# A change to a kernel

A Trainium2 kernel in Tile for eight cores. Each change is traced through the code before it is run; then its result is given, and at the end why.

## The inputs

From the reference program:

~~~python
kernel_name = 'mk_flamingo_gated_d1_seqx_r8_f89165'
~~~

The reference program's inputs, by name, type and shape, before any split over the cores:

~~~text
x: bfloat16 [4, 256, 128]
ctx_1024: bfloat16 [4, 512, 128]
g_xattn: bfloat16 [1]
g_ffn: bfloat16 [1]
L0_xattn_ln_g: bfloat16 [128]
L0_xattn_ln_b: bfloat16 [128]
L0_xattn_cln_g: bfloat16 [128]
L0_xattn_cln_b: bfloat16 [128]
L0_xattn_Wq: bfloat16 [128, 1024]
L0_xattn_Wkv: bfloat16 [128, 128]
L0_xattn_Wo: bfloat16 [1024, 128]
L0_xattn_Wff1: bfloat16 [128, 1024]
L0_xattn_Wff2: bfloat16 [512, 128]
L0_ffn_gate_w: bfloat16 [8, 128]
L0_ffn_correction_bias: bfloat16 [8]
L0_ffn_Wg: bfloat16 [8, 128, 64]
L0_ffn_Wu: bfloat16 [8, 128, 64]
L0_ffn_Wd: bfloat16 [8, 64, 128]
L0_ffn_Wg_s: bfloat16 [128, 64]
L0_ffn_Wu_s: bfloat16 [128, 64]
L0_ffn_Wd_s: bfloat16 [64, 128]
~~~

## The kernel

This version passes the check below.

~~~python
import concourse.tile as tile
from concourse import mybir, bass
F32 = mybir.dt.float32
F16 = mybir.dt.float16
BF = mybir.dt.bfloat16
AF = mybir.ActivationFunctionType
ALU = mybir.AluOpType
ET = mybir.EngineType
EPS = 1e-5
PAD = -1e30
DROP = -3e38
def input_shard_spec():
    return {
        "x": (("core_a", "core_b"), "hbm", None),
        "ctx_1024": (("core_a", "core_b"), None, None),
    }
def kernel(tc, ins, outs):
    nc = tc.nc
    P = 128
    V, A, G, PE = nc.vector, nc.scalar, nc.gpsimd, nc.tensor
    ins = {k: h[tuple(slice(None) for _ in h.shape)] for k, h in ins.items()}
    with tc.sbuf_pool(name="sb", bufs=1) as sb, tc.psum_pool(name="ps", bufs=1) as ps:
        def T(shape, dt, name):
            return sb.tile(shape, dt, name=name)
        def row(n):
            return ins[n].unsqueeze(0)
        with tc.manual_schedule(engines={ET.PE, ET.Activation, ET.DVE, ET.Pool, ET.SP}):
            def load(t, src):
                nc.sync.dma_start(out=t, in_=src)
            x = T([P, 128], BF, "x")
            load(x[:], ins["x"][0])
            ctx = T([P, 4, 128], BF, "ctx")
            ctxv = ins["ctx_1024"][0].rearrange("(p a) c -> p a c", a=4)
            load(ctx[:, 0:2, :], ctxv[:, 0:2, :])
            load(ctx[:, 2:4, :], ctxv[:, 2:4, :])
            wq = T([P, 1024], BF, "wq")
            load(wq[:], ins["L0_xattn_Wq"][:, :])
            gxr = T([2, P], BF, "gxr")
            load(gxr[0:1, :], row("L0_xattn_ln_g"))
            load(gxr[1:2, :], row("L0_xattn_ln_b"))
            gcr = T([2, P], BF, "gcr")
            load(gcr[0:1, :], row("L0_xattn_cln_g"))
            load(gcr[1:2, :], row("L0_xattn_cln_b"))
            wkv = T([P, 128], BF, "wkv")
            load(wkv[:], ins["L0_xattn_Wkv"][:, :])
            wff1 = T([P, 1024], BF, "wff1")
            load(wff1[:], ins["L0_xattn_Wff1"][:, :])
            misc = T([1, 10], BF, "misc")
            load(misc[:, 0:1], row("g_xattn"))
            load(misc[:, 1:2], row("g_ffn"))
            load(misc[:, 2:10], row("L0_ffn_correction_bias"))
            gw = T([8, 128], BF, "gw")
            load(gw[:], ins["L0_ffn_gate_w"][:, :])
            wob = T([P, 8, 128], BF, "wob")
            load(wob[:], ins["L0_xattn_Wo"].rearrange("(j p) c -> p j c", j=8))
            wff2 = T([P, 4, 128], BF, "wff2")
            load(wff2[:], ins["L0_xattn_Wff2"].rearrange("(p a) c -> p a c", a=4))
            wg = T([P, 8, 64], BF, "wg")
            load(wg[:], ins["L0_ffn_Wg"].rearrange("e h i -> h e i"))
            wu = T([P, 8, 64], BF, "wu")
            load(wu[:], ins["L0_ffn_Wu"].rearrange("e h i -> h e i"))
            wsh = T([P, 2, 64], BF, "wsh")
            load(wsh[:, 0, :], ins["L0_ffn_Wg_s"][:, :])
            load(wsh[:, 1, :], ins["L0_ffn_Wu_s"][:, :])
            wd = T([P, 4, 128], BF, "wd")
            load(wd[:], ins["L0_ffn_Wd"].rearrange("e i h -> (e i) h").rearrange("(p a) h -> p a h", a=4))
            wds = T([64, 128], BF, "wds")
            load(wds[:], ins["L0_ffn_Wd_s"][:, :])
            zero = T([P, 512], BF, "zero")
            V.memset(zero[:], 0.0)
            mhalf = T([P, 8], F32, "mhalf")
            V.memset(mhalf[:], -0.5)
            dum = T([P, 1], F32, "dum")
            A.activation(dum[:], mhalf[:, 0:1], AF.Exp)
            ident32 = T([P, P], F32, "ident32")
            G.memset(ident32[:], 1.0)
            G.affine_select(ident32[:], ident32[:], pattern=[[1, P]], compare_op=ALU.is_equal, fill=0.0, base=0, channel_multiplier=-1)
            ident = T([P, P], BF, "ident")
            V.tensor_copy(ident[:], ident32[:])
            ident16 = T([P, P], F16, "ident16")
            V.tensor_copy(ident16[:], ident32[:])
            ones1 = T([1, P], BF, "ones1")
            V.memset(ones1[:], 1.0)
            v1 = T([P, 4, 65], F16, "v1")
            V.memset(v1[:, :, 64:65], 1.0)
            def dummy(d_p, n, cols=512):
                for _ in range(n):
                    PE.matmul(d_p[:, 0:cols], lhsT=zero[:, 0:128], rhs=zero[:, 0:cols], start=True, stop=True)
            d_p = ps.tile([P, 512], F32, name="d_p", tag="proj")
            dummy(d_p, 8)
            st = T([P, 5, 6], F32, "st")
            mv = T([P, 5, 2], F32, "mv")
            vv = T([P, 5], F32, "vv")
            rr = T([P, 5], F32, "rr")
            xh = T([P, 128], F32, "xh")
            ch = T([P, 4, 128], F16, "ch")
            def stats(i, src):
                V.bn_stats(st[:, i, :], src)
                V.bn_aggr(mv[:, i, :], st[:, i, :])
            def rstd(lo, hi, mul, add):
                G.tensor_scalar(vv[:, lo:hi], mv[:, lo:hi, 1], mul, add, op0=ALU.mult, op1=ALU.add)
                G.tensor_tensor(rr[:, lo:hi], vv[:, lo:hi], mhalf[:, lo:hi], op=ALU.pow)
            def chat(a):
                V.tensor_scalar(ch[:, a, :], ctx[:, a, :], mv[:, a, 0:1], rr[:, a:a + 1], op0=ALU.subtract, op1=ALU.mult)
            stats(4, x[:])
            rstd(4, 5, 1.0 + EPS, EPS * EPS)
            stats(0, ctx[:, 0, :])
            stats(1, ctx[:, 1, :])
            rstd(0, 2, 1.0, EPS)
            V.tensor_scalar(xh[:], x[:], mv[:, 4, 0:1], rr[:, 4:5], op0=ALU.subtract, op1=ALU.mult)
            gx_p = ps.tile([P, 2], BF, name="gx_p", tag="sim", bufs=2)
            xT_p = ps.tile([P, P], F32, name="xT_p", tag="sim", bufs=2)
            PE.transpose(gx_p[:], gxr[:], ident[0:2, 0:2])
            PE.transpose(xT_p[:], xh[:], ident32[:])
            gx = T([P, 2], F32, "gx")
            A.copy(gx[:], gx_p[:])
            stats(2, ctx[:, 2, :])
            stats(3, ctx[:, 3, :])
            rstd(2, 4, 1.0, EPS)
            xhi = T([P, P], F16, "xhi")
            xn32 = T([P, P], F32, "xn32")
            xlo = T([P, P], F16, "xlo")
            A.activation(xhi[:], xT_p[:], AF.Identity, scale=gx[:, 0:1], bias=gx[:, 1:2])
            A.activation(xn32[:], xT_p[:], AF.Identity, scale=gx[:, 0:1], bias=gx[:, 1:2])
            G.tensor_tensor(xlo[:], xn32[:], xhi[:], op=ALU.subtract)
            chat(0)
            chat(1)
            qT = T([P, 8, P], F16, "qT")
            kT = T([P, 4, P], F16, "kT")
            cnT = T([P, 4, P], F16, "cnT")
            q_p = ps.tile([P, 8, P], F32, name="q_p", tag="sim", bufs=2)
            gc_p = ps.tile([P, 2], BF, name="gc_p", tag="av", bufs=2)
            cT_p = ps.tile([P, 4, P], F16, name="cT_p", tag="misc")
            k_p = ps.tile([P, 4, P], F32, name="k_p", tag="av", bufs=2)
            fg_p = ps.tile([P, 4, P], F32, name="fg_p", tag="av", bufs=2)
            gc = T([P, 2], F32, "gc")
            wk2 = T([P, 2, 64], BF, "wk2")
            wk2f = wk2[:].rearrange("p a b -> p (a b)")
            def qmm(lo, hi):
                for j in range(lo, hi):
                    PE.matmul(q_p[:, j, :], lhsT=wq[:, j * P:(j + 1) * P], rhs=xhi[:], start=True, stop=True)
            def ff1(f_p, half, xpart, first):
                for a in range(4):
                    wcol = wff1[:, half * 512 + a:half * 512 + 512:4]
                    PE.matmul(f_p[:, a, :], lhsT=wcol, rhs=xpart[:], start=(first and a == 0), stop=not first, skip_group_check=True)
            dummy(d_p, 1)
            PE.transpose(gc_p[:], gcr[:], ident[0:2, 0:2])
            A.copy(gc[:], gc_p[:])
            qmm(0, 2)
            PE.transpose(cT_p[:, 0, :], ch[:, 0, :], ident16[:])
            PE.transpose(cT_p[:, 1, :], ch[:, 1, :], ident16[:])
            qmm(2, 8)
            A.copy(wk2[:], wkv[:, 0:64].unsqueeze(1).broadcast_to([P, 2, 64]))
            V.tensor_scalar(cnT[:, 0:2, :], cT_p[:, 0:2, :], gc[:, 0:1], gc[:, 1:2], op0=ALU.mult, op1=ALU.add)
            PE.matmul(k_p[:, 0:2, :], lhsT=wk2f, rhs=cnT[:, 0:2, :], start=True, stop=True)
            A.copy(qT[:, 0:4, :], q_p[:, 0:4, :])
            A.copy(qT[:, 4:8, :], q_p[:, 4:8, :])
            chat(2)
            chat(3)
            ff1(fg_p, 1, xhi, True)
            V.tensor_copy(kT[:, 0:2, :], k_p[:, 0:2, :])
            PE.transpose(cT_p[:, 2, :], ch[:, 2, :], ident16[:])
            PE.transpose(cT_p[:, 3, :], ch[:, 3, :], ident16[:])
            ff1(fg_p, 1, xlo, False)
            th = T([P, 512], F32, "th")
            A.activation(th[:], fg_p[:].rearrange("p a t -> p (a t)"), AF.Tanh, scale=0.5)
            V.tensor_scalar(cnT[:, 2:4, :], cT_p[:, 2:4, :], gc[:, 0:1], gc[:, 1:2], op0=ALU.mult, op1=ALU.add)
            attn = T([P, 8, 128], F32, "attn")
            ahi = T([P, 8, 128], F16, "ahi")
            alo = T([P, 8, 128], F16, "alo")
            attnT = T([P, 5, 2, P], F16, "attnT")
            attnT32 = T([P, 3, P], F32, "attnT32")
            pt = T([P, 8, 2, 4, P], F16, "pt")
            rinv = T([P, 8, 2], F32, "rinv")
            proj = []
            def sim01(b):
                s_p = ps.tile([P, 2, 2, 2, P], F32, name="s_p", tag="sim", bufs=2)
                for kk in range(2):
                    for j in range(2):
                        for par in range(2):
                            PE.matmul(s_p[:, par, j, kk, :], lhsT=kT[64 * par:64 * par + 64, 2 * b + kk, :],
                                      rhs=qT[64 * par:64 * par + 64, j, :], start=True, stop=True)
                A.activation(pt[:, 0:2, :, 2 * b:2 * b + 2, :].rearrange("p j a k t -> p a j (k t)"),
                             s_p[:].rearrange("p a j k t -> p a j (k t)"), AF.Exp, scale=0.125)
            def sim(j):
                s_p = ps.tile([P, 2, 4, P], F32, name="s_p", tag="sim", bufs=2)
                for kb in range(4):
                    for par in range(2):
                        PE.matmul(s_p[:, par, kb, :], lhsT=kT[64 * par:64 * par + 64, kb, :],
                                  rhs=qT[64 * par:64 * par + 64, j, :], start=True, stop=True)
                A.activation(pt[:, j].rearrange("p a k t -> p (a k t)"), s_p[:].rearrange("p a k t -> p (a k t)"), AF.Exp, scale=0.125)
            def av(j):
                av_p = ps.tile([P, 2, 65], F32, name="av_p", tag="av" if j < 6 else "sim", bufs=2)
                for kb in range(4):
                    for h in range(2):
                        PE.matmul(av_p[:, h, :], lhsT=pt[:, j, h, kb, :], rhs=v1[:, kb, :],
                                  start=(kb == 0 and h == 0), stop=(kb == 3), skip_group_check=True)
                V.reciprocal(rinv[:, j, :], av_p[:, :, 64])
                V.tensor_tensor(attn[:, j].rearrange("p (h d) -> p h d", h=2), av_p[:, :, 0:64], rinv[:, j, :].unsqueeze(2).broadcast_to([P, 2, 64]), op=ALU.mult)
                if j < 5:
                    G.tensor_copy(ahi[:, j], attn[:, j])
                    G.tensor_tensor(alo[:, j], attn[:, j], ahi[:, j], op=ALU.subtract)
            def trans(j):
                if j < 5:
                    aT_p = ps.tile([P, 2, P], F16, name="aT_p", tag="misc")
                    PE.transpose(aT_p[:, 0, :], ahi[:, j, :], ident16[:])
                    PE.transpose(aT_p[:, 1, :], alo[:, j, :], ident16[:])
                    V.tensor_copy(attnT[:, j], aT_p[:])
                else:
                    aT32_p = ps.tile([P, P], F32, name="aT32_p", tag="av", bufs=2)
                    PE.transpose(aT32_p[:], attn[:, j, :], ident32[:])
                    V.tensor_copy(attnT32[:, j - 5], aT32_p[:])
            def oproj(j):
                if j < 5:
                    for h in range(2):
                        PE.matmul(proj[0][:], lhsT=attnT[:, j, h, :], rhs=wob[:, j, :], start=(j == 0 and h == 0), stop=False)
                else:
                    PE.matmul(proj[0][:], lhsT=attnT32[:, j - 5, :], rhs=wo[:, j - 5, :], start=False, stop=(j == 7))
            def ff2(f):
                for a in range(4):
                    PE.matmul(proj[0][:], lhsT=f[:, a * P:(a + 1) * P], rhs=wff2[:, a, :], start=False, stop=False)
            sim01(0)
            fu_p = ps.tile([P, 4, P], F32, name="fu_p", tag="proj")
            PE.matmul(k_p[:, 2:4, :], lhsT=wk2f, rhs=cnT[:, 2:4, :], start=True, stop=True)
            V.tensor_copy(kT[:, 2:4, :], k_p[:, 2:4, :])
            ff1(fu_p, 0, xhi, True)
            ff1(fu_p, 0, xlo, False)
            sim01(1)
            v_p = ps.tile([P, 4, 64], F32, name="v_p", tag="misc")
            for a in range(4):
                PE.matmul(v_p[:, a, :], lhsT=cnT[:, a, :], rhs=wkv[:, 64:128], start=True, stop=True)
            V.tensor_copy(v1[:, :, 0:64], v_p[:])
            sim(2)
            sg = T([P, 512], F32, "sg")
            ff32 = T([P, 512], F32, "ff32")
            V.scalar_tensor_tensor(sg[:], th[:], 1.0, fg_p[:].rearrange("p a t -> p (a t)"), op0=ALU.add, op1=ALU.mult)
            V.scalar_tensor_tensor(ff32[:], sg[:], 0.5, fu_p[:].rearrange("p a t -> p (a t)"), op0=ALU.mult, op1=ALU.mult)
            prm_p = ps.tile([P, 32], F32, name="prm_p", tag="misc")
            PE.matmul(prm_p[:, 0:10], lhsT=ones1[:], rhs=misc[:], start=True, stop=True)
            PE.matmul(prm_p[:, 10:18], lhsT=gw[:], rhs=ident[0:8, 0:8], start=True, stop=True)
            prm = T([P, 18], F32, "prm")
            V.tensor_copy(prm[:], prm_p[:, 0:18])
            avg = T([P, P], F32, "avg")
            G.memset(avg[:], 1.0 / 128)
            sim(3)
            av(0)
            av(1)
            ffhi = T([P, 512], F16, "ffhi")
            fflo = T([P, 512], F16, "fflo")
            tg = T([P, 2], F32, "tg")
            sim(4)
            A.activation(tg[:], prm[:, 0:2], AF.Tanh)
            gm_p = ps.tile([P, 8], F32, name="gm_p", tag="misc")
            PE.matmul(gm_p[:], lhsT=avg[:], rhs=prm[:, 10:18], start=True, stop=True)
            gwc = T([P, 8], F32, "gwc")
            V.tensor_tensor(gwc[:], prm[:, 17:9:-1], gm_p[:, ::-1], op=ALU.subtract)
            av(2)
            sim(5)
            wo = T([P, 3, 128], F32, "wo")
            trans(0)
            av(3)
            G.tensor_copy(ffhi[:], ff32[:])
            sim(6)
            proj.append(ps.tile([P, 128], F32, name="proj_p", tag="proj"))
            oproj(0)
            trans(1)
            av(4)
            G.tensor_copy(wo[:], wob[:, 5:8])
            G.tensor_tensor(fflo[:], ff32[:], ffhi[:], op=ALU.subtract)
            sim(7)
            A.activation(dum[:], mhalf[:, 0:1], AF.Sigmoid)
            oproj(1)
            trans(2)
            av(5)
            ff2(ffhi)
            trans(3)
            av(6)
            oproj(2)
            trans(5)
            oproj(3)
            trans(4)
            av(7)
            trans(6)
            oproj(5)
            oproj(4)
            ff2(fflo)
            oproj(6)
            trans(7)
            oproj(7)
            cbr = T([P, 8], F32, "cbr")
            G.tensor_copy(cbr[:], prm[:, 9:1:-1])
            tg25 = T([P, 1], F32, "tg25")
            G.tensor_scalar(tg25[:], tg[:, 1:2], 2.5, 0.0, op0=ALU.mult, op1=ALU.add)
            proj_p = proj[0]
            gs = T([P, 12], F32, "gs")
            G.memset(gs[:], PAD)
            m1 = T([P, 12], F32, "m1")
            G.memset(m1[:], PAD)
            sfc = T([P, 12], F32, "sfc")
            G.memset(sfc[:], PAD)
            m2 = T([P, 12], F32, "m2")
            G.memset(m2[:], PAD)
            x1 = T([P, 128], F32, "x1")
            V.scalar_tensor_tensor(x1[:], proj_p[:], tg[:, 0:1], x[:], op0=ALU.mult, op1=ALU.add)
            dt_p = ps.tile([P, 512], F32, name="dt_p", tag="sim", bufs=2)
            dummy(dt_p, 2)
            x1T_p = ps.tile([P, P], F32, name="x1T_p", tag="misc")
            PE.transpose(x1T_p[:], x1[:], ident32[:])
            st1 = T([P, 6], F32, "st1")
            mv1 = T([P, 2], F32, "mv1")
            V.bn_stats(st1[:], x1[:])
            V.bn_aggr(mv1[:], st1[:])
            x1T = T([P, P], F32, "x1T")
            V.tensor_copy(x1T[:], x1T_p[:])
            v1e = T([P, 1], F32, "v1e")
            r1 = T([P, 1], F32, "r1")
            G.tensor_scalar(v1e[:], mv1[:, 1:2], 1.0, EPS, op0=ALU.mult, op1=ALU.add)
            G.tensor_tensor(r1[:], v1e[:], mhalf[:, 0:1], op=ALU.pow)
            l_p = ps.tile([P, 8], F32, name="l_p", tag="proj")
            xs_p = ps.tile([64, 2, 128], F32, name="xs_p", tag="misc")
            dummy(dt_p, 2)
            PE.matmul(l_p[:], lhsT=x1T[:], rhs=gwc[:], start=True, stop=True)
            sco = T([P, 8], F32, "sco")
            A.activation(sco[:], l_p[:], AF.Sigmoid, scale=r1[:, 0:1])
            A.activation(dum[:], mhalf[:, 0:1], AF.Silu)
            for b in range(2):
                PE.matmul(xs_p[:, b, :], lhsT=ident32[:, b::2], rhs=x1[:], start=(b == 0), stop=False, skip_group_check=True)
            z = T([P, 128], BF, "z")
            V.tensor_scalar(z[:], x1[:], mv1[:, 0:1], r1[:, 0:1], op0=ALU.subtract, op1=ALU.mult)
            zT_p = ps.tile([P, P], BF, name="zT_p", tag="av", bufs=2)
            PE.transpose(zT_p[:], z[:], ident[:])
            dummy(dt_p, 2)
            sc = T([P, 8], F32, "sc")
            V.tensor_tensor(sc[:], sco[:], cbr[:], op=ALU.add)
            V.tensor_tensor(gs[:, 0:8].rearrange("p (g k) -> p g k", k=2), sc[:, 0::2].unsqueeze(2).broadcast_to([P, 4, 2]),
                            sc[:, 1::2].unsqueeze(2).broadcast_to([P, 4, 2]), op=ALU.add)
            V.max(m1[:, 0:8], gs[:])
            zT = T([P, P], BF, "zT")
            V.tensor_copy(zT[:], zT_p[:])
            gr = T([P, 12], F32, "gr")
            V.match_replace(gr[:], m1[:, 4:12], gs[:], DROP)
            V.scalar_tensor_tensor(sfc[:, 0:8], gr[:, 0:8], -1e38, sc[:], op0=ALU.is_gt, op1=ALU.mult)
            V.max(m2[:, 0:8], sfc[:])
            sr = T([P, 12], F32, "sr")
            V.match_replace(sr[:], m2[:, 4:12], sfc[:], DROP)
            w = T([P, 8, 16], BF, "w")
            ws = T([P, 1], F32, "ws")
            V.scalar_tensor_tensor(w[:, ::-1, :], sr[:, 0:8].unsqueeze(2).broadcast_to([P, 8, 16]), -1e38, sco[:].unsqueeze(2).broadcast_to([P, 8, 16]), op0=ALU.is_gt, op1=ALU.mult, accum_out=ws[:])
            g_p = ps.tile([P, 4, P], F32, name="g_p", tag="sim", bufs=2)
            u_p = ps.tile([P, 4, P], F32, name="u_p", tag="proj")
            sh_p = ps.tile([64, 2, P], F32, name="sh_p", tag="av", bufs=2)
            wgf = wg[:].rearrange("p e i -> p (e i)")
            wuf = wu[:].rearrange("p e i -> p (e i)")
            for a in range(4):
                PE.matmul(g_p[:, a, :], lhsT=wgf[:, a::4], rhs=zT[:], start=True, stop=True)
            for a in range(4):
                PE.matmul(u_p[:, a, :], lhsT=wuf[:, a::4], rhs=zT[:], start=True, stop=True)
            for k in range(2):
                PE.matmul(sh_p[:, k, :], lhsT=wsh[:, k, :], rhs=zT[:], start=True, stop=True)
            si = [T([P, 2, P], BF, "si0"), T([P, 2, P], BF, "si1")]
            for h in range(2):
                A.activation(si[h][:], g_p[:, 2 * h:2 * h + 2], AF.Silu)
            ssi = T([64, P], F32, "ssi")
            A.activation(ssi[:], sh_p[:, 0, :], AF.Silu)
            sus = T([64, P], F32, "sus")
            A.mul(sus[:], sh_p[:, 1, :], tg[0:64, 1:2])
            shh = T([64, P], BF, "shh")
            G.tensor_tensor(shh[:], ssi[:], sus[:], op=ALU.mult)
            hu = [T([P, 2, P], BF, "hu0"), T([P, 2, P], BF, "hu1")]
            for h in range(2):
                V.tensor_tensor(hu[h][:], si[h][:], u_p[:, 2 * h:2 * h + 2], op=ALU.mult)
            cw_p = ps.tile([P, P], F32, name="cw_p", tag="av", bufs=2)
            PE.matmul(cw_p[:], lhsT=w[:].rearrange("p e i -> p (e i)"), rhs=ident[:], start=True, stop=True)
            ws_p = ps.tile([64, 2], F32, name="ws_p", tag="av", bufs=2)
            for b in range(2):
                PE.matmul(ws_p[:, b:b + 1], lhsT=ident32[:, b::2], rhs=ws[:], start=True, stop=True)
            for b in range(2):
                PE.matmul(xs_p[:, b, :], lhsT=shh[:, b::2], rhs=wds[:], start=False, stop=(b == 1), skip_group_check=True)
            dummy(dt_p, 2)
            xs = T([64, 2, 128], F32, "xs")
            A.copy(xs[:], xs_p[:])
            wse = T([64, 2], F32, "wse")
            V.tensor_scalar(wse[:], ws_p[:], 1.0 / 16, 1e-20, op0=ALU.mult, op1=ALU.add)
            rn = T([64, 2], F32, "rn")
            hw = [T([P, 2, P], BF, "hw0"), T([P, 2, P], BF, "hw1")]
            V.tensor_tensor(hw[0][:], hu[0][:], cw_p[:].unsqueeze(1).broadcast_to([P, 2, P]), op=ALU.mult)
            V.tensor_tensor(hw[1][:], hu[1][:], cw_p[:].unsqueeze(1).broadcast_to([P, 2, P]), op=ALU.mult)
            V.reciprocal(wse[:], wse[:])
            G.tensor_tensor(rn[:], wse[:], tg25[0:64, 0:1].broadcast_to([64, 2]), op=ALU.mult)
            ro_p = ps.tile([64, 2, 512], F32, name="ro_p", tag="sim", bufs=2)
            for h in range(2):
                for b in range(2):
                    for a in range(2):
                        PE.matmul(ro_p[:, b, 0:128], lhsT=hw[h][:, a, b::2], rhs=wd[:, 2 * h + a, :], start=(h == 0 and a == 0), stop=(h == 1 and a == 1), skip_group_check=True)
            x2 = T([64, 2, 128], BF, "x2")
            for b in range(2):
                V.scalar_tensor_tensor(x2[:, b, :], ro_p[:, b, 0:128], rn[:, b:b + 1], xs[:, b, :], op0=ALU.mult, op1=ALU.add)
        every = T([64, 8, 256], BF, "every")
        with tc.collective(replica_groups=[list(range(8))], shared_outs=[every[:]], sems=1) as cc:
            (recv,) = cc.sems
            n = cc.remote_dma_broadcast_einops(every[:], x2[:].rearrange("p b c -> p (b c)"), remote_sem=recv, repeat="R p f -> S p R f")
            cc.wait_inc(recv, n, acquire=[every[:]])
        nc.sync.dma_start(out=outs[0][:, :, :].flatten_outer_dims().rearrange("(r p b) c -> p r (b c)", r=8, p=64), in_=every[:])
~~~

## The check

Each version is built for the chip and then run in the instruction-level simulator with its race detector on. The run must end, and the outputs must be finite and agree with the reference within bounds. A version can fail by a data race, a semaphore race, a deadlock, NaN or inf, wrong values, a read of memory that it has not written, or a refusal by the build. The simulator fills memory that was never written with NaN and refuses most reads of bytes that still belong to an earlier tile. Tile gives a tile its slot at its first write; tiles of one tag take their slots in the order in which the code first writes them, while other ready work may be reordered; a deadlock over slots is found when the kernel is built. The race detector takes semaphore waits and drains, with what follows from them, as order. Queue order serves between TensorE's matmuls and transposes, except in the row-tile case below; on another engine it does not order a compute instruction's write after an earlier compute instruction's read, whatever the distance. It also counts as data races, when nothing orders them, two engines on one PSUM bank and 32-partition quadrant, reads included; two matmuls from different row tiles of one tiling mode into one bank and quadrant; and two Pool instructions in which different Q7 cores both read or both write the same 16 partitions, the cores being counted from each operand's start partition. A wait on an engine's compute instruction covers its earlier compute instructions. Most reads of SBUF or PSUM bytes last written under another tensor's name are refused, padding included.

## Change 1, to the kernel above

~~~diff
--- before.py
+++ after.py
@@ -94,19 +94,24 @@
             rr = T([P, 5], F32, "rr")
             xh = T([P, 128], F32, "xh")
             ch = T([P, 4, 128], F16, "ch")
-            def stats(i, src):
-                V.bn_stats(st[:, i, :], src)
-                V.bn_aggr(mv[:, i, :], st[:, i, :])
             def rstd(lo, hi, mul, add):
                 G.tensor_scalar(vv[:, lo:hi], mv[:, lo:hi, 1], mul, add, op0=ALU.mult, op1=ALU.add)
                 G.tensor_tensor(rr[:, lo:hi], vv[:, lo:hi], mhalf[:, lo:hi], op=ALU.pow)
             def chat(a):
                 V.tensor_scalar(ch[:, a, :], ctx[:, a, :], mv[:, a, 0:1], rr[:, a:a + 1], op0=ALU.subtract, op1=ALU.mult)
-            stats(4, x[:])
+            def bn(i, src):
+                V.bn_stats(st[:, i, :], src)
+            def aggr(i):
+                V.bn_aggr(mv[:, i, :], st[:, i, :])
+            bn(4, x[:])
+            aggr(4)
             rstd(4, 5, 1.0 + EPS, EPS * EPS)
-            stats(0, ctx[:, 0, :])
-            stats(1, ctx[:, 1, :])
+            bn(0, ctx[:, 0, :])
+            bn(1, ctx[:, 1, :])
+            aggr(0)
+            aggr(1)
             rstd(0, 2, 1.0, EPS)
+            bn(2, ctx[:, 2, :])
             V.tensor_scalar(xh[:], x[:], mv[:, 4, 0:1], rr[:, 4:5], op0=ALU.subtract, op1=ALU.mult)
             gx_p = ps.tile([P, 2], BF, name="gx_p", tag="sim", bufs=2)
             xT_p = ps.tile([P, P], F32, name="xT_p", tag="sim", bufs=2)
@@ -114,14 +119,14 @@
             PE.transpose(xT_p[:], xh[:], ident32[:])
             gx = T([P, 2], F32, "gx")
             A.copy(gx[:], gx_p[:])
-            stats(2, ctx[:, 2, :])
-            stats(3, ctx[:, 3, :])
+            bn(3, ctx[:, 3, :])
+            aggr(2)
+            aggr(3)
             rstd(2, 4, 1.0, EPS)
             xhi = T([P, P], F16, "xhi")
             xn32 = T([P, P], F32, "xn32")
             xlo = T([P, P], F16, "xlo")
             A.activation(xhi[:], xT_p[:], AF.Identity, scale=gx[:, 0:1], bias=gx[:, 1:2])
-            A.activation(xn32[:], xT_p[:], AF.Identity, scale=gx[:, 0:1], bias=gx[:, 1:2])
             G.tensor_tensor(xlo[:], xn32[:], xhi[:], op=ALU.subtract)
             chat(0)
             chat(1)
@@ -147,23 +152,23 @@
             PE.transpose(gc_p[:], gcr[:], ident[0:2, 0:2])
             A.copy(gc[:], gc_p[:])
             qmm(0, 2)
+            A.copy(wk2[:], wkv[:, 0:64].unsqueeze(1).broadcast_to([P, 2, 64]))
+            A.copy(qT[:, 0:2, :], q_p[:, 0:2, :])
             PE.transpose(cT_p[:, 0, :], ch[:, 0, :], ident16[:])
             PE.transpose(cT_p[:, 1, :], ch[:, 1, :], ident16[:])
             qmm(2, 8)
-            A.copy(wk2[:], wkv[:, 0:64].unsqueeze(1).broadcast_to([P, 2, 64]))
             V.tensor_scalar(cnT[:, 0:2, :], cT_p[:, 0:2, :], gc[:, 0:1], gc[:, 1:2], op0=ALU.mult, op1=ALU.add)
             PE.matmul(k_p[:, 0:2, :], lhsT=wk2f, rhs=cnT[:, 0:2, :], start=True, stop=True)
-            A.copy(qT[:, 0:4, :], q_p[:, 0:4, :])
-            A.copy(qT[:, 4:8, :], q_p[:, 4:8, :])
+            A.activation(xn32[:], xT_p[:], AF.Identity, scale=gx[:, 0:1], bias=gx[:, 1:2])
+            A.copy(kT[:, 1, :], k_p[:, 1, :])
+            A.copy(qT[:, 2:4, :], q_p[:, 2:4, :])
             chat(2)
             chat(3)
             ff1(fg_p, 1, xhi, True)
-            V.tensor_copy(kT[:, 0:2, :], k_p[:, 0:2, :])
+            V.tensor_copy(kT[:, 0, :], k_p[:, 0, :])
             PE.transpose(cT_p[:, 2, :], ch[:, 2, :], ident16[:])
             PE.transpose(cT_p[:, 3, :], ch[:, 3, :], ident16[:])
             ff1(fg_p, 1, xlo, False)
-            th = T([P, 512], F32, "th")
-            A.activation(th[:], fg_p[:].rearrange("p a t -> p (a t)"), AF.Tanh, scale=0.5)
             V.tensor_scalar(cnT[:, 2:4, :], cT_p[:, 2:4, :], gc[:, 0:1], gc[:, 1:2], op0=ALU.mult, op1=ALU.add)
             attn = T([P, 8, 128], F32, "attn")
             ahi = T([P, 8, 128], F16, "ahi")
@@ -213,15 +218,18 @@
             def oproj(j):
                 if j < 5:
                     for h in range(2):
-                        PE.matmul(proj[0][:], lhsT=attnT[:, j, h, :], rhs=wob[:, j, :], start=(j == 0 and h == 0), stop=False)
+                        PE.matmul(proj[0][:], lhsT=attnT[:, j, h, :], rhs=wob[:, j, :], start=False, stop=False)
                 else:
                     PE.matmul(proj[0][:], lhsT=attnT32[:, j - 5, :], rhs=wo[:, j - 5, :], start=False, stop=(j == 7))
-            def ff2(f):
+            def ff2(f, first):
                 for a in range(4):
-                    PE.matmul(proj[0][:], lhsT=f[:, a * P:(a + 1) * P], rhs=wff2[:, a, :], start=False, stop=False)
+                    PE.matmul(proj[0][:], lhsT=f[:, a * P:(a + 1) * P], rhs=wff2[:, a, :], start=(first and a == 0), stop=False)
             sim01(0)
+            th = T([P, 512], F32, "th")
+            A.activation(th[:], fg_p[:].rearrange("p a t -> p (a t)"), AF.Tanh, scale=0.5)
             fu_p = ps.tile([P, 4, P], F32, name="fu_p", tag="proj")
             PE.matmul(k_p[:, 2:4, :], lhsT=wk2f, rhs=cnT[:, 2:4, :], start=True, stop=True)
+            V.tensor_copy(qT[:, 4:8, :], q_p[:, 4:8, :])
             V.tensor_copy(kT[:, 2:4, :], k_p[:, 2:4, :])
             ff1(fu_p, 0, xhi, True)
             ff1(fu_p, 0, xlo, False)
@@ -229,12 +237,16 @@
             v_p = ps.tile([P, 4, 64], F32, name="v_p", tag="misc")
             for a in range(4):
                 PE.matmul(v_p[:, a, :], lhsT=cnT[:, a, :], rhs=wkv[:, 64:128], start=True, stop=True)
-            V.tensor_copy(v1[:, :, 0:64], v_p[:])
-            sim(2)
             sg = T([P, 512], F32, "sg")
             ff32 = T([P, 512], F32, "ff32")
             V.scalar_tensor_tensor(sg[:], th[:], 1.0, fg_p[:].rearrange("p a t -> p (a t)"), op0=ALU.add, op1=ALU.mult)
             V.scalar_tensor_tensor(ff32[:], sg[:], 0.5, fu_p[:].rearrange("p a t -> p (a t)"), op0=ALU.mult, op1=ALU.mult)
+            ffhi = T([P, 512], F16, "ffhi")
+            fflo = T([P, 512], F16, "fflo")
+            G.tensor_copy(ffhi[:], ff32[:])
+            G.tensor_tensor(fflo[:], ff32[:], ffhi[:], op=ALU.subtract)
+            V.tensor_copy(v1[:, :, 0:64], v_p[:])
+            sim(2)
             prm_p = ps.tile([P, 32], F32, name="prm_p", tag="misc")
             PE.matmul(prm_p[:, 0:10], lhsT=ones1[:], rhs=misc[:], start=True, stop=True)
             PE.matmul(prm_p[:, 10:18], lhsT=gw[:], rhs=ident[0:8, 0:8], start=True, stop=True)
@@ -245,45 +257,41 @@
             sim(3)
             av(0)
             av(1)
-            ffhi = T([P, 512], F16, "ffhi")
-            fflo = T([P, 512], F16, "fflo")
             tg = T([P, 2], F32, "tg")
             sim(4)
-            A.activation(tg[:], prm[:, 0:2], AF.Tanh)
             gm_p = ps.tile([P, 8], F32, name="gm_p", tag="misc")
             PE.matmul(gm_p[:], lhsT=avg[:], rhs=prm[:, 10:18], start=True, stop=True)
             gwc = T([P, 8], F32, "gwc")
             V.tensor_tensor(gwc[:], prm[:, 17:9:-1], gm_p[:, ::-1], op=ALU.subtract)
+            proj.append(ps.tile([P, 128], F32, name="proj_p", tag="proj"))
+            ff2(ffhi, True)
             av(2)
+            wo = T([P, 3, 128], F32, "wo")
+            G.tensor_copy(wo[:], wob[:, 5:8])
             sim(5)
-            wo = T([P, 3, 128], F32, "wo")
+            ff2(fflo, False)
             trans(0)
             av(3)
-            G.tensor_copy(ffhi[:], ff32[:])
             sim(6)
-            proj.append(ps.tile([P, 128], F32, name="proj_p", tag="proj"))
             oproj(0)
             trans(1)
             av(4)
-            G.tensor_copy(wo[:], wob[:, 5:8])
-            G.tensor_tensor(fflo[:], ff32[:], ffhi[:], op=ALU.subtract)
             sim(7)
             A.activation(dum[:], mhalf[:, 0:1], AF.Sigmoid)
+            A.activation(tg[:], prm[:, 0:2], AF.Tanh)
             oproj(1)
             trans(2)
             av(5)
-            ff2(ffhi)
+            oproj(2)
             trans(3)
             av(6)
-            oproj(2)
             trans(5)
             oproj(3)
+            av(7)
             trans(4)
-            av(7)
             trans(6)
             oproj(5)
             oproj(4)
-            ff2(fflo)
             oproj(6)
             trans(7)
             oproj(7)
@@ -369,8 +377,8 @@
             hu = [T([P, 2, P], BF, "hu0"), T([P, 2, P], BF, "hu1")]
             for h in range(2):
                 V.tensor_tensor(hu[h][:], si[h][:], u_p[:, 2 * h:2 * h + 2], op=ALU.mult)
-            cw_p = ps.tile([P, P], F32, name="cw_p", tag="av", bufs=2)
-            PE.matmul(cw_p[:], lhsT=w[:].rearrange("p e i -> p (e i)"), rhs=ident[:], start=True, stop=True)
+            cw_p = ps.tile([P, P], BF, name="cw_p", tag="av", bufs=2)
+            PE.transpose(cw_p[:], w[:].rearrange("p e i -> p (e i)"), ident[:])
             ws_p = ps.tile([64, 2], F32, name="ws_p", tag="av", bufs=2)
             for b in range(2):
                 PE.matmul(ws_p[:, b:b + 1], lhsT=ident32[:, b::2], rhs=ws[:], start=True, stop=True)
@@ -380,10 +388,10 @@
             xs = T([64, 2, 128], F32, "xs")
             A.copy(xs[:], xs_p[:])
             wse = T([64, 2], F32, "wse")
-            V.tensor_scalar(wse[:], ws_p[:], 1.0 / 16, 1e-20, op0=ALU.mult, op1=ALU.add)
             rn = T([64, 2], F32, "rn")
             hw = [T([P, 2, P], BF, "hw0"), T([P, 2, P], BF, "hw1")]
             V.tensor_tensor(hw[0][:], hu[0][:], cw_p[:].unsqueeze(1).broadcast_to([P, 2, P]), op=ALU.mult)
+            V.tensor_scalar(wse[:], ws_p[:], 1.0 / 16, 1e-20, op0=ALU.mult, op1=ALU.add)
             V.tensor_tensor(hw[1][:], hu[1][:], cw_p[:].unsqueeze(1).broadcast_to([P, 2, P]), op=ALU.mult)
             V.reciprocal(wse[:], wse[:])
             G.tensor_tensor(rn[:], wse[:], tg25[0:64, 0:1].broadcast_to([64, 2]), op=ALU.mult)
~~~

### Trace

1. The diff, hunk by hunk.
 - Statistics: `stats` splits into `bn` and `aggr`. `bn(2)` moves ahead of `xh` and `bn(3)` stays after it. Tiles touched are st and mv.
 - `A.activation(xn32[:], ...)` is removed after `xhi`. The next line, `G.tensor_tensor(xlo[:], xn32[:], xhi[:], ...)`, stays as context.
 - q/k block: the `wk2` copy moves up. qT is copied in parts 0:2 and 2:4 on ScalarE. The `xn32` activation reappears after the first k_p matmul. kT 1 goes to ScalarE and kT 0 to VectorE. `th` leaves this block.
 - `oproj` loses its start flag, and `ff2` gains `first`.
 - `th` comes after `sim01(0)`, and qT 4:8 goes to VectorE after the second k_p matmul.
 - `sg`, `ff32`, `ffhi` and `fflo` move ahead of the v1 copy.
 - `proj_p` and `ff2` move up, and so does `wo`. `tg` moves after Sigmoid. The tail order of `av`, `trans` and `oproj` changes.
 - `cw_p` becomes a BF transpose.
 - The `wse` scaling moves between hw0 and hw1.

2. Statistics. Do all mv columns exist before use? `rstd(0, 2)` reads mv 0 and 1, both aggregated just above it. `rstd(2, 4)` comes after `aggr(2)` and `aggr(3)`. Each `aggr(i)` reads the st slice i that `bn(i)` wrote. The consumers `chat(0..3)` follow their rstd. Every read has its writer earlier in the code.

3. xn32. The lines after the change read in this order:
 - `xn32 = T([P, P], F32, "xn32")`
 - `A.activation(xhi[:], xT_p[:], AF.Identity, ...)`
 - `G.tensor_tensor(xlo[:], xn32[:], xhi[:], op=ALU.subtract)`
 - much later, after `PE.matmul(k_p[:, 0:2, :], ...)`: `A.activation(xn32[:], xT_p[:], AF.Identity, ...)`

 Who writes xn32 before the Pool read? The lines between `T(...)` and the subtract write only xhi. Before `T(...)` nothing can name the tile. The name is created once and is not inside a loop, so no earlier trip fills it.

4. Could the dependency tracking place the late activation first? Dependencies come from the access history as instructions are traced. When the Pool subtract is traced, xn32 has no writer in that history, so the subtract gets no read-after-write edge to ScalarE for xn32. The later activation is traced as a write after that read, so the edge points from the subtract to the activation. The order is thus fixed the wrong way: the Pool read comes first.

5. Is there a second subtract after the late activation? Following the diff to its end, no added line writes xlo. The only writer of xlo stays the context line. `ff1(fg_p, 1, xlo, False)` and `ff1(fu_p, 0, xlo, False)` consume what that line produced.

6. What would the subtract read? Tile gives a tile its slot at its first write, and xn32 has not had one at that point. Its 512 bytes per partition are never written before this read. If it still went through, the fill would be NaN, and NaN would spread into xlo, fg_p, th and ff32. The read itself comes ahead of any such consequence.

7. q and k copies. kT 1 on ScalarE and kT 0 on VectorE both read the k_p bank. Tile serializes two engines on one bank within a tensor, so no collision follows. qT 0:2 on ScalarE reads q_p bank 0 while `qmm(2, 8)` writes columns 2 to 7, of which 2 and 3 share that bank. The same tracking orders the pair. `sim01(0)` needs qT 0:2 and kT 0:2, both already written in the code.

8. Slots of tag sim. gx_p and xT_p take the two slots, q_p follows gx_p, and `s_p` of `sim01(0)` follows xT_p. The late xn32 activation is xT_p's last reader and is written before `sim01(0)`. `s_p` of `sim01(1)` follows q_p, whose last reader, the VectorE copy of qT 4:8, waits only on earlier work. No cycle appears.

9. Accumulation in proj_p. `ff2(ffhi, True)` sets start only at a = 0, and that matmul covers all 128 columns. The Trainium skill says the first matmul of a group clears the bits of its bank and later ones without the flag add. All later `ff2` and `oproj` matmuls carry start False, and `oproj(7)` is still last. The slot comes from fu_p, last read by `ff32`, which is written earlier. The sum is the same set of terms.

10. Moved work. `ff32` needs th and fu_p, both earlier. `ffhi` precedes `ff2(ffhi, True)`, and `fflo` precedes `ff2(fflo, False)`. `wo` is written before `oproj(5)`. `tg` follows prm and is first read at x1. `av(7)` ahead of `trans(4)` changes no producer: alo 4 came from `av(4)`.

11. Tail. `cw_p` in BF matches its BF input w; the Trainium skill says transposes write the input dtype and VectorE may read PSUM in any dtype. Its values are copies of w, so the product with hu keeps its meaning. `wse` is scaled before `V.reciprocal(wse[:], wse[:])`, and rn comes after. These edits hold.

12. Weighing. One fault is found, and it is certain on every schedule: the Pool subtract reads xn32 before its only writer. It lies early in the kernel, ahead of everything else changed after it. NaN would only be a consequence of that read, and a build refusal over an unplaced tile is a lesser possibility that the printed lines do not show. The forecast is a failure by a read of never-written memory.

Verdict before the run: it reads memory that it has not written, or goes out of bounds (chance of passing: 3 in 100).

### Result

The version read memory that it had not written, or went out of bounds.

~~~text
concourse.bass_interp.WorkerFailure: Worker process crashed during simulation: 1 (exit code 1), 3 (exit code 1), 4 (exit code 1), 5 (exit code 1), 6 (exit code 1), 7 (exit code 1), 8 (exit code 1)
Worker 1 raised RuntimeError: Attempt to read data for sbuf tensor xn32_196 (id: 38) accessed memory that's uninitialized
(The other workers' errors are in this exception's `raised`, and on stderr.)
~~~

## Trying a fix

Step 3 found this fault: `xn32_196` (id 38) is the tile that `G.tensor_tensor(xlo[:], xn32[:], xhi[:], op=ALU.subtract)` reads before its only writer. The subtract has to follow the moved ScalarE activation and still precede `ff1(fg_p, 1, xlo, False)`.

~~~diff
--- before.py
+++ after.py
@@ -128,5 +128,4 @@
             xlo = T([P, P], F16, "xlo")
             A.activation(xhi[:], xT_p[:], AF.Identity, scale=gx[:, 0:1], bias=gx[:, 1:2])
-            G.tensor_tensor(xlo[:], xn32[:], xhi[:], op=ALU.subtract)
             chat(0)
             chat(1)
@@ -161,4 +160,5 @@
             PE.matmul(k_p[:, 0:2, :], lhsT=wk2f, rhs=cnT[:, 0:2, :], start=True, stop=True)
             A.activation(xn32[:], xT_p[:], AF.Identity, scale=gx[:, 0:1], bias=gx[:, 1:2])
+            G.tensor_tensor(xlo[:], xn32[:], xhi[:], op=ALU.subtract)
             A.copy(kT[:, 1, :], k_p[:, 1, :])
             A.copy(qT[:, 2:4, :], q_p[:, 2:4, :])
~~~

The subtract now has both xn32 and xhi written ahead of it, and both xlo consumers stay behind it. On Pool only work with no need of xlo was passed. xT_p is still last read before `sim01(0)` takes its slot, so no cycle appears. The first fault stopped the run early and may hide another, but the slots, accumulation flags and BF `cw_p` recount cleanly. Chance of passing: 88 in 100.

The patched version passed the check.

The passing run confirms that the moved subtract closes the fault and that it hid no other the check sees; the patched version was not run on a chip. The patch cures the fault and keeps the whole change, with the activation in its late place. In the forecast, "On Pool only work with no need of xlo was passed" names work that is not there: no Pool instruction stands between the two places.

## Why change 1 failed

Tile derives dependencies from the accesses as they are traced, so a read has a producer only if that write stands earlier in the code. Before the change, the activation stood directly above the subtract and gave it that edge.

A chip would be harmed too. By the code the subtract takes whatever bytes the slot holds, and xlo feeds both fg_p and fu_p. What the bytes would be is not run.

The trace in hindsight. The forecast was right. Step 3 decided it, by listing the tile's accesses in code order; step 4 showed that tracking fixes that order the wrong way, and step 5 that no later subtract mends it.

Step 10 is false in "is first read at x1": the first reader of tg is `G.tensor_scalar(tg25[:], tg[:, 1:2], 2.5, ...)`, which stands before x1. It too follows the moved Tanh, so nothing changes.

Step 12 left open a build refusal over an unplaced tile. The message settles it: the program was built, and the failure came during simulation. The trace named no second fault, and the patched version showed none.

To carry over. When an edit delays the only write of a tile, list every reader of that tile and check that each still stands after the write in the code; Tile orders a write that is traced after a read behind that read.
